# A change to a kernel

A Trainium2 kernel in Tile for eight cores. Each change is traced through the code before it is run; then its result is given, and at the end why.

## The inputs

From the reference program:

~~~python
kernel_name = 'mk_flamingo_gated_d1_seqx_r2_3557a7'
~~~

The reference program's inputs, by name, type and shape, before any split over the cores:

~~~text
x: bfloat16 [16, 512, 512]
ctx_1024: bfloat16 [16, 512, 512]
g_xattn: bfloat16 [1]
g_ffn: bfloat16 [1]
L0_xattn_Wq: bfloat16 [512, 1024]
L0_xattn_Wk: bfloat16 [512, 1024]
L0_xattn_Wv: bfloat16 [512, 1024]
L0_xattn_Wo: bfloat16 [1024, 512]
L0_ffn_W_r: bfloat16 [512, 512]
L0_ffn_W_k: bfloat16 [512, 512]
L0_ffn_W_v: bfloat16 [512, 512]
L0_ffn_mu_r: bfloat16 [512]
L0_ffn_mu_k: bfloat16 [512]
~~~

## The kernel

This version passes the check below.

~~~python
from concourse import mybir
import concourse.bass as bass
from concourse.libnrt import PhysicalAddress, get_dma_mask_from_physical, logical_to_physical_core_id
F32 = mybir.dt.float32
BF = mybir.dt.bfloat16
I32 = mybir.dt.int32
AF = mybir.ActivationFunctionType
ALU = mybir.AluOpType
B = 2
S = 512
D = 512
H = 16
NP = 8
VW = 66
EPS = 1e-5
CLAMP = 60.0
SUM_LO, SUM_HI = 1e-18, 1e25
def input_shard_spec():
    ax = ("core_a", "core_b", "hbm")
    return {"x": (ax, None, None), "ctx_1024": (ax, None, None)}
def kernel(tc, ins, outs):
    nc = tc.nc
    out = outs[0]
    x_d, c_d = ins["x"], ins["ctx_1024"]
    groups = [list(range(8))]
    with (
        tc.sbuf_pool(name="const", bufs=1) as cst,
        tc.sbuf_pool(name="work", bufs=2) as wk,
        tc.sbuf_pool(name="recv", bufs=1) as rp,
        tc.psum_pool(name="ps_s", bufs=2) as ps_s,
        tc.psum_pool(name="ps_m", bufs=2) as ps_m,
        tc.psum_pool(name="ps_o", bufs=1) as ps_o,
        tc.psum_pool(name="ps_t", bufs=1) as ps_t,
    ):
        x_sb = [cst.tile([128, 4, D], BF, name=f"x{b}") for b in range(B)]
        c_sb = [wk.tile([128, 4, D], BF, name="raw", bufs=3) for b in range(B)]
        wq = cst.tile([128, 4, 1024], BF, name="wq")
        wk_ = cst.tile([128, 4, 1024], BF, name="wk_")
        wv = cst.tile([128, 4, 1024], BF, name="wv")
        wo = cst.tile([128, 8, D], BF, name="wo")
        wfrT = cst.tile([128, 4, 4, 128], BF, name="wfrT")
        wfkT = cst.tile([128, 4, 4, 128], BF, name="wfkT")
        wfvT = cst.tile([128, 4, 4, 128], BF, name="wfvT")
        def load_act(dst, src, b, lo=0, hi=4):
            nc.sync.dma_start(out=dst[:, lo:hi, :],
                              in_=src[b].rearrange("(t p) d -> p t d", p=128)[:, lo:hi, :])
        def load_w(dst, name, lo=None, hi=None):
            src = ins[name].rearrange("(c p) n -> p c n", p=128)
            if lo is None:
                nc.sync.dma_start(out=dst[:], in_=src)
            else:
                nc.sync.dma_start(out=dst[:, :, lo:hi], in_=src[:, :, lo:hi])
        load_act(c_sb[0], c_d, 0, 0, 2)
        load_act(c_sb[0], c_d, 0, 2, 4)
        load_w(wk_, "L0_xattn_Wk", 0, 256)
        load_act(x_sb[0], x_d, 0)
        load_w(wk_, "L0_xattn_Wk", 256, 512)
        load_w(wq, "L0_xattn_Wq", 0, 512)
        load_w(wv, "L0_xattn_Wv", 0, 512)
        load_w(wk_, "L0_xattn_Wk", 512, 1024)
        load_w(wq, "L0_xattn_Wq", 512, 1024)
        load_w(wv, "L0_xattn_Wv", 512, 1024)
        mu = cst.tile([128, 2, 4], BF, name="mu")
        g_raw = cst.tile([128, 2], BF, name="g_raw")
        wfk = wk.tile([128, 4, D], BF, name="raw", bufs=3)
        load_w(wfk, "L0_ffn_W_k")
        load_act(c_sb[1], c_d, 1)
        load_act(x_sb[1], x_d, 1)
        load_w(wo, "L0_xattn_Wo")
        nc.sync.dma_start(out=mu[:, 0, :], in_=ins["L0_ffn_mu_r"].rearrange("(c p) -> p c", p=128))
        nc.sync.dma_start(out=mu[:, 1, :], in_=ins["L0_ffn_mu_k"].rearrange("(c p) -> p c", p=128))
        nc.sync.dma_start(out=g_raw[:, 0:1], in_=ins["g_xattn"][:].partition_broadcast(128))
        nc.sync.dma_start(out=g_raw[:, 1:2], in_=ins["g_ffn"][:].partition_broadcast(128))
        wfr = wk.tile([128, 4, D], BF, name="raw", bufs=3)
        load_w(wfr, "L0_ffn_W_r")
        wfv = wk.tile([128, 4, D], BF, name="raw", bufs=3)
        load_w(wfv, "L0_ffn_W_v")
        ident = cst.tile([128, 128], BF, name="ident")
        nc.gpsimd.memset(ident[:], 1.0)
        nc.gpsimd.affine_select(ident[:], ident[:], [[-1, 128]], ALU.is_equal, 0.0,
                                base=0, channel_multiplier=1)
        power = cst.tile([128, 4], F32, name="power")
        nc.gpsimd.memset(power[:], -0.5)
        vaug = [cst.tile([128, 4, H, VW], BF, name=f"vaug{b}") for b in range(B)]
        nc.gpsimd.memset(vaug[0][:, :, :, 64:66], 1.0)
        band = cst.tile([128, 2, 384], BF, name="band")
        nc.gpsimd.memset(band[:], 8.0 * CLAMP)
        for lo, sgn in ((0, -1), (256, 1)):
            blk = band[:, :, lo:lo + 128]
            nc.gpsimd.affine_select(blk, blk, [[0, 2], [sgn, 128]], ALU.is_ge, -16384.0,
                                    base=0, channel_multiplier=-sgn)
        nc.gpsimd.memset(vaug[1][:, :, :, 64:66], 1.0)
        every = [rp.tile([128, 7, D], BF, name=f"every{i}") for i in range(3)]
        every += [rp.tile([128, 7, D // 2], BF, name=f"half{i}") for i in range(2)]
        for e in every:
            nc.gpsimd.memset(e[:].rearrange("p r d -> p (r d)").bitcast(F32), 0.0)
        ones = cst.tile([128, 128], BF, name="ones")
        nc.gpsimd.memset(ones[:], 1.0)
        flags = cst.tile([128, 8, 4], F32, name="flags")
        flag = cst.tile([128, 1], I32, name="flag")
        mub = cst.tile([128, 2, 4, 128], BF, name="mub")
        gt = cst.tile([128, 2], F32, name="gt")
        mu32 = cst.tile([128, 4], F32, name="mu32")
        rcs = cst.tile([128, 32, 4], F32, name="rcs")
        def small_consts():
            nc.scalar.activation(gt[:], g_raw[:], AF.Tanh)
            nc.gpsimd.tensor_scalar(gt[:, 1:2], gt[:, 1:2], 0.5, None, ALU.mult)
            for p in range(3, NP):
                nc.gpsimd.tensor_scalar(wo[:, p, :], wo[:, p, :], gt[:, 0:1], None, ALU.mult)
            nc.gpsimd.tensor_copy(mu32[:], mu[:, 0, :])
            nc.gpsimd.tensor_copy(mub[:], mu[:].unsqueeze(3).to_broadcast([128, 2, 4, 128]))
        def gate_ops():
            for p in range(3):
                yield nc.vector.tensor_scalar(wo[:, p, :], wo[:, p, :], gt[:, 0:1], None, ALU.mult)
        def rstd_ops(var, n, res):
            h = wk.tile([128, n], F32, name=f"nv{n}", bufs=3)
            y = wk.tile([128, n], F32, name=f"ny{n}", bufs=4)
            res.append(y)
            nc.gpsimd.tensor_scalar(h[:], var, EPS, None, ALU.add)
            yield nc.gpsimd.tensor_tensor(y[:], h[:], power[:, 0:n], ALU.pow)
        def transpose_block(dst, src, on_act=False, wide=False):
            if wide:
                pt = ps_m.tile([128, 512], F32, name="pm")[:].bitcast(BF)
            else:
                pt = ps_t.tile([128, 512], BF, name="pt")
            for c in range(4):
                nc.tensor.transpose(pt[:, c * 128:(c + 1) * 128], src[:, c * 128:(c + 1) * 128], ident[:])
            res = pt[:, 0:512].rearrange("p (c t) -> p c t", c=4)
            if on_act:
                nc.scalar.activation(dst, res, AF.Copy)
            else:
                nc.vector.tensor_copy(dst, res)
        def stats(mv, src):
            st = wk.tile([128, 6], F32, name="st")
            nc.vector.bn_stats(st[:], src)
            nc.vector.bn_aggr(mv, st[:])
        cT = [None] * B
        xnT = [None] * B
        def flip_many(dst, srcs, pt, act, scale=None):
            for k, src in enumerate(srcs):
                for c in range(4):
                    o = k * 512 + c * 128
                    nc.tensor.transpose(pt[:, o:o + 128], src[:, c * 128:(c + 1) * 128], ident[:])
            n = len(srcs)
            res = pt.rearrange("p (t c q) -> p t c q", t=n, c=4)
            if act:
                nc.scalar.activation(dst[:, 0:act], res[:, 0:act], AF.Copy, scale=1.0 if scale is None else scale)
            if act < n:
                nc.vector.tensor_copy(dst[:, act:n], res[:, act:n])
        def flip_pair(dst, srcs, act, scale=None):
            pt = ps_m.tile([128, 512], F32, name="pm")[:].bitcast(BF)
            flip_many(dst, srcs, pt, act, scale)
        def prep_c(b, t):
            if cT[b] is None:
                cT[b] = wk.tile([128, 4, 4, 128], BF, name="cT")
            flip_pair(cT[b][:, t:t + 2], [c_sb[b][:, t + k, :] for k in range(2)], 2)
        mv4 = {}
        def prep_x_ops(b, t, g=2):
            mv = wk.tile([128, g, 2], F32, name=f"mv{g}", bufs=2)
            sts = []
            for k in range(g):
                st = wk.tile([128, 6], F32, name="st", bufs=4)
                yield nc.vector.bn_stats(st[:], x_sb[b][:, t + k, :])
                sts.append(st)
            for k in range(g):
                yield nc.vector.bn_aggr(mv[:, k, :], sts[k][:])
            res = []
            for k in range(0, g, 2):
                mvs[b, t + k] = (mv[:, k:k + 2, :], res, k)
            yield from rstd_ops(mv[:, :, 1], g, res)
        mvs = {}
        def norm_x_ops(b, t):
            mv, (rs,), o = mvs[b, t]
            xn = wk.tile([128, 2, D], BF, name="xn2")
            mvs[b, t] = xn
            for k in range(2):
                yield nc.vector.tensor_scalar(xn[:, k, :], x_sb[b][:, t + k, :], mv[:, k, 0:1], rs[:, o + k:o + k + 1],
                                              ALU.subtract, ALU.mult)
        def prep_x(b, t, act=1):
            if xnT[b] is None:
                xnT[b] = wk.tile([128, 4, 4, 128], BF, name="xnT")
            xn = mvs.pop((b, t))
            flip_pair(xnT[b][:, t:t + 2], [xn[:, k, :] for k in range(2)], act)
        def transpose_weight(raw, dst, t, scale=None, act=2):
            flip_pair(dst[:, t:t + 2], [raw[:, t + k, :] for k in range(2)], act, scale)
        def proj_v(b, t, n):
            pm = ps_m.tile([128, 512], F32, name="pm")
            for c in range(4):
                nc.tensor.matmul(pm[:], lhsT=cT[b][:, t, c, :],
                                 rhs=wv[:, c, n * 512:(n + 1) * 512], start=c == 0, stop=c == 3)
            nc.scalar.activation(vaug[b][:, t, n * 8:(n + 1) * 8, 0:64],
                                 pm[:].rearrange("p (h d) -> p h d", h=8), AF.Copy)
        kT, qT = {}, {}
        def proj(dst, nm, w, src, b, p):
            pm = ps_m.tile([128, 512], F32, name="pm")
            for c in range(4):
                nc.tensor.matmul(pm[:].rearrange("p (t q) -> p t q", t=4), lhsT=w[:, c, p * 128:(p + 1) * 128],
                                 rhs=src[b][:, :, c, :],
                                 start=c == 0, stop=c == 3)
            t = wk.tile([128, S], BF, name=nm, bufs=12)
            nc.scalar.activation(t[:], pm[:], AF.Copy)
            dst[b, p] = t
        def proj_k(b, p):
            proj(kT, "kT", wk_, cT, b, p)
        def proj_q(b, p):
            proj(qT, "qT", wq, xnT, b, p)
        def kblocks(i):
            return [j for j in (i - 1, i, i + 1) if 0 <= j < 4]
        def scores(b, i, p):
            js = kblocks(i)
            w = 128 * len(js)
            k, q = kT[b, p], qT[b, p]
            sp = ps_s.tile([128, 2, 512], F32, name="sp")
            for n, j in enumerate(js):
                for h in range(2):
                    nc.tensor.matmul(sp[:, h, n * 128:(n + 1) * 128],
                                     lhsT=k[64 * h:64 * h + 64, j * 128:(j + 1) * 128],
                                     rhs=q[64 * h:64 * h + 64, i * 128:(i + 1) * 128], start=True, stop=True)
            return sp
        def clamp(b, i, p, sp):
            w = 128 * len(kblocks(i))
            sc = wk.tile([128, 2, 384], F32, name="sc", bufs=3)
            off = 128 if i == 0 else 0
            nc.vector.scalar_tensor_tensor(sc[:, :, 0:w], sp[:, :, 0:w], -8.0 * CLAMP,
                                           band[:, :, off:off + w], ALU.max, ALU.min)
            return sc
        def expo(b, i, p, sc):
            w = 128 * len(kblocks(i))
            PT = wk.tile([128, 2, 384], BF, name="PT", bufs=4)
            nc.scalar.activation(PT[:, :, 0:w], sc[:, :, 0:w], AF.Exp, scale=0.125)
            return PT
        ons, pos, ots = {}, {}, {}
        def attend(b, i, p, PT):
            js = kblocks(i)
            r = b * 4 + i
            if p == 0:
                ons[r] = wk.tile([128, 1024], BF, name="on", bufs=2)
            if p % 2 == 0:
                pos[r] = ps_o.tile([128, 4, 65], F32, name="po")
            po = pos[r]
            for h in range(2):
                for n, j in enumerate(js):
                    nc.tensor.matmul(po[:, 2 * (p % 2) + h, :], lhsT=PT[:, h, n * 128:(n + 1) * 128],
                                     rhs=vaug[b][:, j, 2 * p + h, 0:65],
                                     start=n == 0, stop=n == len(js) - 1)
        def recip(b, i, p):
            r = b * 4 + i
            nc.vector.reciprocal(rcs[:, r * 4 + p // 2, :].unsqueeze(2), pos[r][:, :, 64:65])
        def scale(b, i, p):
            r = b * 4 + i
            g = p // 2
            rc = rcs[:, r * 4 + g, :].unsqueeze(2)
            nc.vector.tensor_tensor(ons[r][:, g * 256:(g + 1) * 256].rearrange("p (h d) -> p h d", h=4),
                                    pos[r][:, :, 0:64], rc.to_broadcast([128, 4, 64]), ALU.mult)
        def flip_on(r, half):
            if half == 0:
                ots[r] = wk.tile([128, 8, 128], BF, name="ot", bufs=2)
            transpose_block(ots[r][:, 4 * half:4 * half + 4, :], ons[r][:, 512 * half:512 * half + 512], on_act=True)
        x1s = {}
        x2T = {}
        mixed, kss, sgs = {}, {}, {}
        def out_proj(b, t, part=(0, 8)):
            r = b * 4 + t
            if part[0] == 0:
                pms[r] = ps_m.tile([128, 512], F32, name="pm")
            for p in range(*part):
                nc.tensor.matmul(pms[r][:], lhsT=ots[r][:, p, :], rhs=wo[:, p, :],
                                 start=p == 0, stop=p == NP - 1)
        pms, xns = {}, {}
        def norm2_ops(b, t):
            r = b * 4 + t
            x1 = wk.tile([128, D], F32, name="x1", bufs=3)
            x1s[r] = x1
            yield nc.vector.tensor_tensor(x1[:], pms.pop(r)[:], x_sb[b][:, t, :], ALU.add)
            st = wk.tile([128, 6], F32, name="st", bufs=4)
            yield nc.vector.bn_stats(st[:], x1[:])
            mv = wk.tile([128, 2], F32, name="mv1", bufs=4)
            yield nc.vector.bn_aggr(mv[:], st[:])
            res = []
            yield from rstd_ops(mv[:, 1:2], 1, res)
            xn = wk.tile([128, D], BF, name="xn", bufs=2)
            xns[r] = xn
            yield nc.vector.tensor_scalar(xn[:], x1[:], mv[:, 0:1], res[0][:], ALU.subtract, ALU.mult)
        def turn(b, t):
            r = b * 4 + t
            x2 = wk.tile([128, 4, 130], BF, name="x2T", bufs=2)
            if t == 0:
                nc.gpsimd.memset(x2[:, :, 0:2], 0.0)
            else:
                nc.vector.tensor_copy(x2[:, :, 0:2], x2T[r - 1][:, :, 128:130])
            transpose_block(x2[:, :, 2:130], xns.pop(r)[:], on_act=True, wide=r >= 4)
            x2T[r] = x2
        def mix_ops(b, t):
            r = b * 4 + t
            cur = x2T[r][:, :, 2:130]
            prv = x2T[r][:, :, 1:129]
            df = wk.tile([128, 4, 128], BF, name="df", bufs=2)
            yield nc.vector.tensor_tensor(df[:], cur, prv, ALU.subtract)
            xr = wk.tile([128, 4, 128], BF, name="xr", bufs=2)
            xk = wk.tile([128, 4, 128], BF, name="xk", bufs=2)
            if r >= 5:
                yield nc.vector.tensor_tensor(xk[:], df[:], mub[:, 1], ALU.mult)
                yield nc.vector.tensor_tensor(xk[:], xk[:], prv, ALU.add)
            else:
                nc.gpsimd.tensor_tensor(xk[:], df[:], mub[:, 1], ALU.mult)
                nc.gpsimd.tensor_tensor(xk[:], xk[:], prv, ALU.add)
            nc.gpsimd.tensor_tensor(xr[:], df[:], mub[:, 0], ALU.mult)
            nc.gpsimd.tensor_tensor(xr[:], xr[:], prv, ALU.add)
            mixed[r] = (xr, xk)
        def ffn_k(b, t):
            xr, xk = mixed[b * 4 + t]
            pk = ps_m.tile([128, 512], F32, name="pm")
            for n in range(4):
                for c in range(4):
                    nc.tensor.matmul(pk[:, n * 128:(n + 1) * 128], lhsT=wfkT[:, n, c, :],
                                     rhs=xk[:, c, :], start=c == 0, stop=c == 3)
            ks = wk.tile([128, 512], BF, name="ks")
            ka = wk.tile([128, 512], F32, name="ka", bufs=1)
            nc.scalar.activation(ka[:], pk[:], AF.Relu)
            nc.scalar.activation(ks[:], ka[:], AF.Square)
            kss[b * 4 + t] = ks
        def ffn_r(b, t):
            xr, xk = mixed[b * 4 + t]
            pr = ps_m.tile([128, 512], F32, name="pm")
            for c in range(4):
                nc.tensor.matmul(pr[:].rearrange("p (t q) -> p t q", t=4), lhsT=xr[:, c, :], rhs=wfrT[:, :, c, :],
                                 start=c == 0, stop=c == 3)
            sg = wk.tile([128, D], F32, name="sg")
            nc.scalar.activation(sg[:], pr[:], AF.Tanh, scale=0.5)
            sgs[b * 4 + t] = sg
        def ffn_v(b, t):
            ks = kss.pop(b * 4 + t)
            pv = ps_m.tile([128, 512], F32, name="pm")
            for c in range(4):
                nc.tensor.matmul(pv[:].rearrange("p (t q) -> p t q", t=4), lhsT=ks[:, c * 128:(c + 1) * 128],
                                 rhs=wfvT[:, :, c, :], start=c == 0, stop=c == 3)
            pms[b * 4 + t] = pv
        def finish_ops(b, t):
            sg, pv = sgs.pop(b * 4 + t), pms.pop(b * 4 + t)
            x1 = x1s[b * 4 + t]
            if t < 3:
                yield nc.vector.scalar_tensor_tensor(sg[:], sg[:], 1.0, pv[:], ALU.add, ALU.mult)
                y = wk.tile([128, D], BF, name="y")
                ys[b * 4 + t] = y
                yield nc.gpsimd.tensor_tensor(y[:], sg[:], x1[:], ALU.add)
                return
            y = wk.tile([128, D], BF, name="y")
            ys[b * 4 + t] = y
            eng = nc.vector if b else nc.gpsimd
            for h in range(2):
                cols = slice(h * 256, h * 256 + 256)
                yield nc.vector.scalar_tensor_tensor(sg[:, cols], sg[:, cols], 1.0, pv[:, cols], ALU.add, ALU.mult)
                yield eng.tensor_tensor(y[:, cols], sg[:, cols], x1[:, cols], ALU.add)
        ys = {}
        outv = out.rearrange("(r b) s d -> b s r d", r=8)
        def gather(cc, b, t, y):
            rows = slice(t * 128, (t + 1) * 128)
            parts = [(t, 0, D)] if t < 3 else [(3, 0, 256), (4, 256, 512)]
            if t == 3:
                nc.scalar.dma_start(out=outv[b, rows, 0, :], in_=y[:])
            for arm in tc.SwitchCoreId([mybir.EngineType.Pool, mybir.EngineType.SP], n=256):
                first = arm.logical - arm.logical % 8
                phys = [logical_to_physical_core_id(first + r, arm.node_id_4, trn_type="TRN2") for r in range(8)]
                masks = [get_dma_mask_from_physical(p, phys[0]) for p in phys]
                r = arm.logical % 8
                if r:
                    to = PhysicalAddress.from_phys(phys[0])
                    for n, lo, hi in parts:
                        cc.remote_dma(every[n][:, r - 1, :], y[:, lo:hi], remote_sem=cc.sems[n], pid=to.pnc,
                                      routing_id=to.rid, dma_engine_mask=masks[r])
                else:
                    if t == 0:
                        cc.wait_entry_barrier(synchronizes=[e[:] for e in every])
                    inc = sum(bin(m).count("1") for m in masks[1:])
                    for n, lo, hi in parts:
                        cc.wait_inc(cc.sems[n], inc, acquire=[every[n][:]])
                    if t < 3:
                        nc.sync.dma_start(out=outv[b, rows, 0, :], in_=y[:])
                    for n, lo, hi in parts:
                        nc.sync.dma_start(out=outv[b, rows, 1:8, lo:hi], in_=every[n][:])
        mine = cst.tile([128, 4], F32, name="mine")
        def check_sums():
            ext = wk.tile([128, 2], F32, name="ext", bufs=1)
            sums = rcs[:].rearrange("p a b -> p (a b)")
            yield nc.vector.tensor_reduce(ext[:, 0:1], sums, mybir.AxisListType.X, ALU.max)
            yield nc.vector.tensor_reduce(ext[:, 1:2], sums, mybir.AxisListType.X, ALU.min)
            yield nc.vector.tensor_scalar(ext[:, 0:1], ext[:, 0:1], 1.0 / SUM_LO, None, ALU.is_gt)
            yield nc.vector.scalar_tensor_tensor(mine[:], ext[:, 1:2].to_broadcast([128, 4]), 1.0 / SUM_HI,
                                           ext[:, 0:1].to_broadcast([128, 4]), ALU.is_lt, ALU.add)
        def share_flag(cc):
            cc.remote_dma_broadcast_einops(flags[:], mine[:], remote_sem=cc.sems[5], repeat="R p f -> S p R f")
        def gathers():
            for b in range(B):
                yield
                shared = [e[:] for e in every] + ([flags[:]] if b else [])
                with tc.collective(replica_groups=groups, shared_outs=shared, sems=5 + b,
                                   stream=f"post{b}") as cc:
                    for t in range(4):
                        if t:
                            yield
                        if b and t == 1:
                            share_flag(cc)
                        gather(cc, b, t, ys.pop(b * 4 + t))
                        if b and t == 3:
                            cc.wait_inc(cc.sems[5], 16, acquire=[flags[:]])
            yield
        gath = gathers()
        next(gath)
        NU = 64
        units = [(r // 4, r % 4, p) for r in range(8) for p in range(NP)]
        Z, M, ends = {}, {}, set()
        def put(where, n, *fs):
            where.setdefault(n, []).extend(fs)
        def micro(n, gen, plan):
            for k, count in enumerate(plan):
                put(M, n + k, *[lambda: next(gen, None)] * count)
        def warm(k):
            pt = ps_t.tile([128, 512], BF, name="pt")
            for _ in range(k):
                nc.tensor.transpose(pt[:, 0:128], ident[:], ident[:])
        last = {}
        def flip_half(dst, src, pt, act):
            for c in range(2):
                nc.tensor.transpose(pt[:, c * 128:(c + 1) * 128], src[:, c * 128:(c + 1) * 128], ident[:])
            res = pt[:, 0:256].rearrange("p (c t) -> p c t", c=2)
            if act:
                nc.scalar.activation(dst, res, AF.Copy)
            else:
                nc.vector.tensor_copy(dst, res)
        def last_out(lo, hi):
            for p in range(lo, hi):
                nc.tensor.matmul(x1s[7], lhsT=ots[7][:, p, :], rhs=wo[:, p, :], start=False, stop=p == NP - 1)
        def last_rounds():
            u, v = units[62:64]
            turn(1, 2)
            x1 = x1s[7] = ps_s.tile([128, 2, 512], F32, name="sp")[:, 0, :]
            spare = ps_s.tile([128, 2, 512], F32, name="sp")
            turned = spare[:, 0, :].bitcast(BF)
            ots[7] = wk.tile([128, 8, 128], BF, name="ot", bufs=2)
            flip_many(ots[7][:, 0:4, :].unsqueeze(1), [ons[7][:, 0:512]], spare[:, 1, 0:256].bitcast(BF), 1)
            nc.tensor.matmul(x1, lhsT=ident[:], rhs=x_sb[1][:, 3, :], start=True, stop=False)
            attend(*u, PTs.pop(u))
            attend(*v, PTs.pop(v))
            flip_half(ots[7][:, 4:6, :], ons[7][:, 512:768], ps_t.tile([128, 512], BF, name="pt"), True)
            mix6 = mix_ops(1, 2)
            next(mix6)
            recip(*v)
            scale(*v)
            next(mix6)
            last_out(0, 2)
            flip_half(ots[7][:, 6:8, :], ons[7][:, 768:1024], turned, False)
            last_out(2, 8)
            for _ in mix6:
                pass
            for _ in finish_ops(1, 1):
                pass
            ffn_k(1, 2)
            ffn_r(1, 2)
            x2 = wk.tile([128, 4, 130], BF, name="x2T", bufs=2)
            nc.vector.tensor_copy(x2[:, :, 0:2], x2T[6][:, :, 128:130])
            for _ in check_sums():
                pass
            st = wk.tile([128, 6], F32, name="st", bufs=4)
            nc.vector.bn_stats(st[:], x1)
            mv = wk.tile([128, 2], F32, name="mv1", bufs=4)
            nc.vector.bn_aggr(mv[:], st[:])
            res = []
            for _ in rstd_ops(mv[:, 1:2], 1, res):
                pass
            next(gath)
            xn = wk.tile([128, D], BF, name="xn", bufs=2)
            for h in range(2):
                cols = slice(h * 256, h * 256 + 256)
                nc.vector.tensor_scalar(xn[:, cols], x1[:, cols], mv[:, 0:1], res[0][:], ALU.subtract, ALU.mult)
            for h in range(2):
                flip_half(x2[:, 2 * h:2 * h + 2, 2:130], xn[:, h * 256:h * 256 + 256],
                          turned if h else ps_t.tile([128, 512], BF, name="pt"), False)
            ffn_v(1, 2)
            df = wk.tile([128, 4, 128], BF, name="df", bufs=2)
            xr = wk.tile([128, 4, 128], BF, name="xr", bufs=2)
            xk = wk.tile([128, 4, 128], BF, name="xk", bufs=2)
            halves = [slice(0, 2), slice(2, 4)]
            prvs = [x2[:, cs, 1:129] for cs in halves]
            for cs, prv in zip(halves, prvs):
                nc.vector.tensor_tensor(df[:, cs], x2[:, cs, 2:130], prv, ALU.subtract)
            for cs in halves:
                nc.vector.tensor_tensor(xk[:, cs], df[:, cs], mub[:, 1, cs], ALU.mult)
            for cs, prv in zip(halves, prvs):
                nc.vector.tensor_tensor(xk[:, cs], xk[:, cs], prv, ALU.add)
            for c in range(4):
                nc.scalar.activation(xr[:, c], df[:, c], AF.Copy, scale=mu32[:, c:c + 1])
            sg, x1b = sgs.pop(6), x1s[6]
            y = ys[6] = wk.tile([128, D], BF, name="y")
            nc.vector.scalar_tensor_tensor(sg[:], sg[:], 1.0, pms.pop(6)[:], ALU.add, ALU.mult)
            nc.gpsimd.tensor_tensor(y[:, 0:256], sg[:, 0:256], x1b[:, 0:256], ALU.add)
            nc.vector.tensor_tensor(xr[:], xr[:], x2[:, :, 1:129], ALU.add)
            nc.vector.tensor_tensor(y[:, 256:512], sg[:, 256:512], x1b[:, 256:512], ALU.add)
            next(gath)
            ks = wk.tile([128, 512], BF, name="ks")
            ka = wk.tile([128, 512], F32, name="ka", bufs=1)
            for h, pk in enumerate((ps_m.tile([128, 512], F32, name="pm"), spare[:, 1, :])):
                cols = slice(h * 256, h * 256 + 256)
                for n in range(2):
                    for c in range(4):
                        nc.tensor.matmul(pk[:, n * 128:(n + 1) * 128], lhsT=wfkT[:, 2 * h + n, c, :],
                                         rhs=xk[:, c, :], start=c == 0, stop=c == 3)
                nc.scalar.activation(ka[:, cols], pk[:, 0:256], AF.Relu)
            for h in range(2):
                cols = slice(h * 256, h * 256 + 256)
                nc.vector.tensor_tensor(ks[:, cols], ka[:, cols], ka[:, cols], ALU.mult)
            sg = wk.tile([128, D], F32, name="sg")
            parts = [slice(0, 256), slice(256, 512)]
            for h, cols in enumerate(parts):
                pr = ps_m.tile([128, 512], F32, name="pm")[:, 0:256]
                for c in range(4):
                    nc.tensor.matmul(pr.rearrange("p (t q) -> p t q", t=2), lhsT=xr[:, c, :],
                                     rhs=wfrT[:, 2 * h:2 * h + 2, c, :], start=c == 0, stop=c == 3)
                nc.scalar.activation(sg[:, cols], pr, AF.Tanh, scale=0.5)
            y = ys[7] = wk.tile([128, D], BF, name="y")
            pvs = [ps_m.tile([128, 512], F32, name="pm")[:, 0:256], spare[:, 0, 0:256]]
            for h, pv in enumerate(pvs):
                for c in range(4):
                    nc.tensor.matmul(pv.rearrange("p (t q) -> p t q", t=2), lhsT=ks[:, c * 128:(c + 1) * 128],
                                     rhs=wfvT[:, 2 * h:2 * h + 2, c, :], start=c == 0, stop=c == 3)
            for cols, pv in zip(parts, pvs):
                nc.vector.scalar_tensor_tensor(sg[:, cols], sg[:, cols], 1.0, pv, ALU.add, ALU.mult)
                nc.vector.tensor_tensor(y[:, cols], sg[:, cols], x1[:, cols], ALU.add)
            next(gath)
        L = lambda f, *a: (lambda: f(*a))
        K, Q, V = (lambda b, p: L(proj_k, b, p)), (lambda b, p: L(proj_q, b, p)), (lambda b, t, h: L(proj_v, b, t, h))
        W = lambda raw, dst, t, act=2: L(transpose_weight, raw, dst, t, gt[:, 1:2] if raw is wfv else None, act)
        plan = {
            0: (Q(0, 2), Q(0, 3), K(0, 4), Q(0, 4)),
            1: (K(0, 5), Q(0, 5), V(0, 0, 1)),
            2: (K(0, 6), Q(0, 6), K(0, 7), Q(0, 7)),
            3: (V(0, 1, 1), V(0, 2, 0), L(prep_c, 1, 0), L(prep_c, 1, 2), small_consts),
            4: (V(0, 2, 1), L(prep_x, 1, 0, 0), L(prep_x, 1, 2, 2), W(wfk, wfkT, 0)),
            5: (W(wfk, wfkT, 2, 0), K(1, 0)),
            6: (V(0, 3, 0), W(wfr, wfrT, 0, 0)),
            7: (V(0, 3, 1), W(wfr, wfrT, 2, 0), K(1, 1)),
            8: (W(wfv, wfvT, 0), Q(1, 0), Q(1, 1), W(wfv, wfvT, 2)),
            9: (K(1, 2), Q(1, 2)),
            10: (K(1, 3), Q(1, 3)),
            12: (K(1, 4), Q(1, 4)),
            13: (K(1, 5), Q(1, 5), V(1, 0, 0)),
            14: (V(1, 1, 0),),
            15: (K(1, 6),),
            16: (Q(1, 6), K(1, 7)),
            17: (Q(1, 7), V(1, 0, 1)),
            18: (V(1, 1, 1),),
            19: (V(1, 2, 0),),
            20: (V(1, 2, 1),),
            23: (V(1, 3, 0),),
            24: (V(1, 3, 1),),
        }
        for d, work in plan.items():
            put(Z, d, *work)
        micro(1, prep_x_ops(1, 0), (12,))
        micro(2, norm_x_ops(1, 0), (2,))
        micro(2, prep_x_ops(1, 2), (12,))
        micro(3, norm_x_ops(1, 2), (2,))
        micro(5, gate_ops(), (3,))
        for r in range(8):
            b, t = r // 4, r % 4
            n = 4 * r
            if r < 7:
                Z.setdefault(n + 3, []).insert(1, L(flip_on, r, 0))
            if r < 7:
                if r >= 5:
                    n -= 1
                put(Z, n + 5, L(flip_on, r, 1))
                put(Z, n + 6, L(out_proj, b, t))
                micro(n + 7, norm2_ops(b, t), (3, 2))
            if r < 6:
                Z.setdefault(n + 9, []).insert(0, L(turn, b, t))
                micro(n + 10, mix_ops(b, t), (4,))
                if r == 5:
                    put(Z, n + 11, lambda: None, L(ffn_k, b, t))
                    put(Z, n + 12, L(ffn_r, b, t), L(ffn_v, b, t))
                else:
                    Z.setdefault(n + 11, []).extend([L(ffn_k, b, t), L(ffn_r, b, t)])
                    put(Z, n + 12, L(ffn_v, b, t))
            if r < 5:
                micro(n + 13, finish_ops(b, t), (4 if t == 3 else 2,))
                ends.add(n + 13)
        E = mybir.EngineType
        with tc.manual_schedule(engines={E.PE, E.Activation, E.DVE, E.Pool}):
            warm(24)
            cT[0] = wk.tile([128, 4, 4, 128], BF, name="cT")
            for t in (0, 2):
                pt = ps_s.tile([128, 2, 512], F32, name="sp")[:, 0, :].bitcast(BF)
                flip_many(cT[0][:, t:t + 2], [c_sb[0][:, t + k, :] for k in range(2)], pt, 2 - t)
            for _ in prep_x_ops(0, 0, 4):
                pass
            for t in (0, 2):
                for _ in norm_x_ops(0, t):
                    pass
            for p in range(4):
                proj_k(0, p)
            proj_v(0, 0, 0)
            proj_v(0, 1, 0)
            prep_x(0, 0, 2)
            prep_x(0, 2, 0)
            proj_q(0, 0)
            proj_q(0, 1)
            PTs, ahead, late = {}, [], []
            for d in range(32):
                now = units[2 * d:2 * d + 2]
                prev = units[2 * d - 2:2 * d] if d else []
                sps = [ahead.pop() if ahead else scores(*now[0]), scores(*now[1])]
                todo = list(Z.get(d, ()))
                small = list(M.get(d, ()))
                def one():
                    if small:
                        small.pop(0)()
                scs = []
                for u, sp in zip(now, sps):
                    scs.append(clamp(*u, sp))
                    while late:
                        late.pop(0)()
                    one()
                if now:
                    PTs[now[0]] = expo(*now[0], scs[0])
                if todo:
                    todo.pop(0)()
                for u in prev:
                    attend(*u, PTs.pop(u))
                if prev:
                    recip(*prev[1])
                    one()
                    scale(*prev[1])
                while small and d < 20:
                    one()
                if now:
                    PTs[now[1]] = expo(*now[1], scs[1])
                for f in [lambda: None] + todo:
                    f()
                    if 19 < d < 31 and not ahead and units[2 * d + 2][0::2] in qT:
                        ahead.append(scores(*units[2 * d + 2]))
                late = small
                if d in ends or d == 31:
                    for f in late:
                        f()
                    late = []
                if d in ends:
                    next(gath)
            last_rounds()
        bad = wk.tile([128, 1], BF, name="bad", bufs=1)
        nc.vector.tensor_reduce(bad[:], flags[:], mybir.AxisListType.XY, ALU.max)
        cnt = ps_s.tile([128, 2, 512], F32, name="sp")
        nc.tensor.matmul(cnt[:, 0, 0:1], lhsT=ones[:], rhs=bad[:], start=True, stop=True)
        nc.vector.tensor_copy(flag[:], cnt[:, 0, 0:1])
        again = nc.values_load(flag[0:1, 0:1], min_val=0, max_val=256)
        def true_max_scores(b, i, p):
            js = kblocks(i)
            w = 128 * len(js)
            k, q = kT[b, p], qT[b, p]
            sp = ps_s.tile([128, 2, 512], F32, name="sp")
            for h in range(2):
                nc.tensor.matmul(sp[:, h, 0:w], lhsT=q[64 * h:64 * h + 64, i * 128:(i + 1) * 128],
                                 rhs=k[64 * h:64 * h + 64, js[0] * 128:js[0] * 128 + w], start=True, stop=True)
            sc = wk.tile([128, 2, 384], F32, name="sc", bufs=3)
            nc.vector.tensor_copy(sc[:, :, 0:w], sp[:, :, 0:w])
            for j, sgn in ((i - 1, 1), (i + 1, -1)):
                if 0 <= j < 4:
                    lo = 0 if j < i else w - 128
                    blk = sc[:, :, lo:lo + 128]
                    nc.gpsimd.affine_select(blk, blk, [[0, 2], [sgn, 128]], ALU.is_ge, -3e38,
                                            base=0, channel_multiplier=-sgn)
            mx = wk.tile([128, 2], F32, name="mx", bufs=1)
            nc.vector.tensor_reduce(mx[:], sc[:, :, 0:w], mybir.AxisListType.X, ALU.max)
            nc.vector.tensor_scalar(mx[:], mx[:], -0.125, None, ALU.mult)
            P = wk.tile([128, 2, 384], BF, name="PT", bufs=4)
            PT = wk.tile([128, 2, 384], BF, name="PT", bufs=4)
            for h in range(2):
                nc.scalar.activation(P[:, h, 0:w], sc[:, h, 0:w], AF.Exp, bias=mx[:, h:h + 1], scale=0.125)
                pt = ps_t.tile([128, 512], BF, name="pt")
                for n in range(len(js)):
                    nc.tensor.transpose(pt[:, n * 128:(n + 1) * 128], P[:, h, n * 128:(n + 1) * 128], ident[:])
                nc.vector.tensor_copy(PT[:, h, 0:w], pt[:, 0:w])
            return PT
        def drain(ops):
            for _ in ops:
                pass
        def all_again():
            for b in range(B):
                cT[b] = xnT[b] = None
                raw = wk.tile([128, 4, D], BF, name="raw", bufs=3)
                load_act(raw, c_d, b)
                c_sb[b] = raw
                for t in (0, 2):
                    prep_c(b, t)
                    drain(prep_x_ops(b, t))
                    drain(norm_x_ops(b, t))
                    prep_x(b, t)
                for p in range(NP):
                    proj_k(b, p)
                    proj_q(b, p)
                for t in range(4):
                    r = b * 4 + t
                    for p in range(NP):
                        attend(b, t, p, true_max_scores(b, t, p))
                        if p % 2:
                            recip(b, t, p)
                            scale(b, t, p)
                    flip_on(r, 0)
                    flip_on(r, 1)
                    out_proj(b, t)
                    drain(norm2_ops(b, t))
                    turn(b, t)
                    drain(mix_ops(b, t))
                    ffn_k(b, t)
                    ffn_r(b, t)
                    ffn_v(b, t)
                    drain(finish_ops(b, t))
                    y = ys.pop(r)
                    rows = slice(t * 128, (t + 1) * 128)
                    for half in range(2):
                        cols = slice(half * 256, half * 256 + 256)
                        part = wk.tile([128, 4, 128], BF, name="df", bufs=2)[:, 0:2, :].rearrange("p a b -> p (a b)")
                        nc.vector.tensor_copy(part, y[:, cols])
                        wide = wk.tile([128, 4, D], BF, name="raw", bufs=3)
                        got = wide[:].rearrange("p a d -> p (a d)").rearrange("p (r d) -> p r d", r=8)
                        with tc.collective(replica_groups=groups, shared_outs=[got], sems=1) as cc:
                            cc.remote_dma_broadcast_einops(got, part, remote_sem=cc.sems[0],
                                                           repeat="R p f -> S p R f")
                            cc.wait_inc(cc.sems[0], 16, acquire=[got])
                        nc.sync.dma_start(out=outv[b, rows, :, cols], in_=got)
        with tc.If(again > 0):
            all_again()
~~~

## The check

Each version is built for the chip and then run in the instruction-level simulator with its race detector on. The run must end, and the outputs must be finite and agree with the reference within bounds. A version can fail by a data race, a semaphore race, a deadlock, NaN or inf, wrong values, a read of memory that it has not written, or a refusal by the build. The simulator fills memory that was never written with NaN and refuses most reads of bytes that still belong to an earlier tile. Tile gives a tile its slot at its first write; tiles of one tag take their slots in the order in which the code first writes them, while other ready work may be reordered; a deadlock over slots is found when the kernel is built. The race detector takes semaphore waits and drains, with what follows from them, as order. Queue order serves between TensorE's matmuls and transposes, except in the row-tile case below; on another engine it does not order a compute instruction's write after an earlier compute instruction's read, whatever the distance. It also counts as data races, when nothing orders them, two engines on one PSUM bank and 32-partition quadrant, reads included; two matmuls from different row tiles of one tiling mode into one bank and quadrant; and two Pool instructions in which different Q7 cores both read or both write the same 16 partitions, the cores being counted from each operand's start partition. A wait on an engine's compute instruction covers its earlier compute instructions. Most reads of SBUF or PSUM bytes last written under another tensor's name are refused, padding included.

## Change 1, to the kernel above

~~~diff
--- before.py
+++ after.py
@@ -638,10 +638,8 @@
                     if 19 < d < 31 and not ahead and units[2 * d + 2][0::2] in qT:
                         ahead.append(scores(*units[2 * d + 2]))
                 late = small
-                if d in ends or d == 31:
-                    for f in late:
-                        f()
-                    late = []
+                while late and (d == 31 or (d in ends and (d - 13) // 4 not in ys)):
+                    late.pop(0)()
                 if d in ends:
                     next(gath)
             last_rounds()
~~~

### Trace

1. The diff has one hunk, at the foot of the `for d in range(32)` loop. The unconditional flush of `late` at `d in ends or d == 31` becomes a loop that pops only while `d == 31`, or while `d in ends` and `(d - 13) // 4 not in ys`. No tag, shape, bank or semaphore is edited. What moves is the position of deferred micro-ops relative to `next(gath)`, and so the `y` tiles (tag `y`, `bufs=2` by pool) and whatever else waits in `late`.

2. Values of `ends`: `ends.add(n + 13)` runs for r < 5 with n = 4r, giving 13, 17, 21, 25, 29. `(d - 13) // 4` then gives r = 0 to 4, the row whose `ys` entry the next gather pops. The index is right.

3. How many micro-ops run in a trip? `one()` is called once per clamp (two) and once after `recip`, so three. `while small and d < 20` drains the rest only for d < 20. At d = 13 and 17 `late` is therefore empty, and both versions behave alike. After the last trip, `d == 31` still flushes everything.

4. d = 21, r = 2: `M[21]` holds only the two calls of `finish_ops(0,2)`; mixing of r = 3 is at 22 and norm2 of r = 4 at 23 and 24. Three slots cover two calls. `late` is empty, so this trip closes.

5. d = 29, r = 4: `M[29]` is two calls of `finish_ops(1,0)`, then four of `mix_ops(1,1)` (n = 19, n + 10 = 29). Three slots run the STT, the add into `y`, and the `df` subtraction. Three mix calls remain, and 4 is in `ys`, so they are now deferred. Does `ffn_k(1,1)` read `mixed[5]` too early? It is in `Z[30]`, behind a `lambda: None`; at d = 30 `while late: late.pop(0)()` runs inside the first clamp iteration, before any `todo`. The fourth call runs past the last yield and sets `mixed[5]`. That line closes the question.

6. d = 25, r = 3, is the t = 3 case, where `finish_ops` takes its other branch. `M[25]` is `micro(25, finish_ops(0,3), (4,))`; norm2 of r = 5 is at 26 and 27, and mixing of r = 4 at 26, so there are exactly four calls. The generator gives STT h0, add h0, STT h1, add h1. Is membership in `ys` a sign that `y` is complete? In the t < 3 branch, `ys[b * 4 + t] = y` comes in the same step as the only add. In the t = 3 branch, it stands before `for h in range(2)`, so the first call already sets it.

7. Three slots at d = 25 run STT h0, add h0 (columns 0:256 of `y`) and STT h1. `late` holds one call, add h1 into columns 256:512. The old code ran it. The new condition evaluates `3 not in ys`, which is false, so nothing is popped.

8. `next(gath)` then calls `gather(cc, 0, 3, ys.pop(3))`. For t = 3 it issues `nc.scalar.dma_start(out=outv[b, rows, 0, :], in_=y[:])`, all 512 columns, and on ranks 1 to 7 `cc.remote_dma(every[n][:, r - 1, :], y[:, lo:hi], ...)` with parts 0:256 and 256:512. At that point in the code nothing has written columns 256:512 of this `y`. Add h1 is traced only in the first clamp iteration of d = 26, after the readers.

9. Could dependency tracking place the write first? The read is traced before the write, so Tile records a write after a read: the add waits for the DMA, not the reverse. No earlier write to those columns exists to wait for.

10. What do those bytes hold? Tag `y` has two slots, given at first write: r = 0 and 1 take one each, then r = 2 and 3 reuse them. The tile for r = 3 gets its slot at add h0; its columns 256:512 still carry bytes written under an earlier `y` tile. Such a read is refused, before any comparison of values. All eight cores issue the scalar DMA, so it does not depend on schedule or data.

11. Other effects: the late add's generator keeps `y` in a local variable, so popping `ys` breaks nothing in Python. The generator still has its operands `sg` and `pv`. No semaphore count changes, and no cyclic wait appears, because the late add waits on DMAs that do not depend on it.

12. Weighing: trips 13, 17, 21 and 29 close. Trip 25 certainly sends half of a tile that has not been written. The forecast is a refused read of another tile's bytes; wrong values would only follow if that read were allowed.

Verdict before the run: it reads memory that it has not written, or goes out of bounds (chance of passing: 3 in 100).

### Result

The version read memory that it had not written, or went out of bounds.

~~~text
concourse.bass_interp.WorkerFailure: Worker process crashed during simulation: 2 (exit code 1), 3 (exit code 1), 4 (exit code 1), 5 (exit code 1), 6 (exit code 1), 7 (exit code 1), 8 (exit code 1)
Worker 2 raised RuntimeError: Attempt to read data for sbuf tensor y_2963 (id: 271) accessed memory that's potentially conflicting with
- y_1829 (line 343, id: 207)
(The other workers' errors are in this exception's `raised`, and on stderr.)
~~~

## Trying a fix

Steps 6 to 10 found it: at d = 25 the half-written row-3 tile, y_2963 (id 271), is sent while columns 256:512 still belong to y_1829 (line 343, id 207). The new `not in ys` test needs entry 3 to appear only with the last add.

~~~diff
--- before.py
+++ after.py
@@ -346,9 +346,10 @@
                 return
             y = wk.tile([128, D], BF, name="y")
-            ys[b * 4 + t] = y
             eng = nc.vector if b else nc.gpsimd
             for h in range(2):
                 cols = slice(h * 256, h * 256 + 256)
                 yield nc.vector.scalar_tensor_tensor(sg[:, cols], sg[:, cols], 1.0, pv[:, cols], ALU.add, ALU.mult)
+                if h:
+                    ys[b * 4 + t] = y
                 yield eng.tensor_tensor(y[:, cols], sg[:, cols], x1[:, cols], ALU.add)
         ys = {}
~~~

At d = 25 the three slots leave entry 3 absent, so the loop pops the fourth call, which registers and completes `y` before `next(gath)`. `all_again` drains the generator and still finds its entry. The remaining risk is d = 29: three calls of `mix_ops(1, 1)` now follow the second collective's first gather, but they run at d = 30 before `ffn_k(1, 1)`. Neither the sends nor the entry barrier needs them, so a cyclic wait looks unlikely. Chance of passing: 90 in 100.

The patched version passed the check.

The run confirms that the refused read is gone and that the deferral at d = 29 passes in the simulator; the patched version was not run on a chip. The patch cures the fault: entry 3 now appears in the call that writes columns 256:512, so trip 25 drains that call before the gather. It gives up only the late add there. The t < 3 branch needs no mending, since its key and its only add share a step.

## Why change 1 failed

The deciding rule is that most reads of bytes last written under another tile's name are refused, as this one was; it stands in the stated check, and the missing write is in the code. Before the change, `for f in late: f()` protected these lines by running the last add before `next(gath)`. A chip would be harmed: by the code, stale columns would reach `out` (not run).

The trace in hindsight. Step 7 decided it: three slots, four calls, add h1 left behind; step 6 supplied the early `ys` entry, and step 10 the slot reuse. The result settles that the refusal precedes any value comparison. The listed workers are 2 to 8; why worker 1 is absent, though every core issues the scalar DMA, is left open. The patched version still defers the three mix calls of d = 29, as step 5 allowed.

To carry over. When a flush of deferred generator steps is made conditional on a dictionary key, check for each branch of the generator whether the key is set in an earlier step than the last write to the tile it names (setting it in the same step is enough), and count how many steps have run at that trip.
